# A change to a kernel

A Trainium2 kernel in raw Bass. Each change is traced through the code before it is run; then its result is given, and at the end why.

## The inputs

From the reference program:

~~~python
kernel_name = 'mk_seq_preln_d1_jaxref_r8_30298d'
_drawn_inputs = setup_inputs
def setup_inputs(seed: int=0):
    np.random.seed(seed)
    _w = jnp.asarray
    def _L0_attn_setup():
        import jax, jax.numpy as jnp
        import numpy as np
        D_MODEL = 128
        N_HEADS = 16
        D_HEAD = D_MODEL // N_HEADS
        B, L = (2, 256)
        key = jax.random.key(seed)
        ks = jax.random.split(key, 9)
        s = 1.0 / np.sqrt(D_MODEL)
        inp = {'x': jax.random.normal(ks[0], (B, L, D_MODEL), dtype=jnp.float32)}
        for i, name in enumerate(['wq', 'wk', 'wv', 'wo']):
            inp[name + '_w'] = jax.random.normal(ks[1 + 2 * i], (D_MODEL, D_MODEL), dtype=jnp.float32) * s
            inp[name + '_b'] = jax.random.normal(ks[2 + 2 * i], (D_MODEL,), dtype=jnp.float32) * 0.01
        return inp
    _L0_attn_in = _L0_attn_setup()
    def _L0_ffn_setup():
        import jax, jax.numpy as jnp
        import numpy as np
        NUM_EXPERTS = 8
        TOP_K = 2
        key = jax.random.key(seed)
        ks = jax.random.split(key, 6)
        B, S, D, H, E = (4, 128, 128, 256, NUM_EXPERTS)
        x = jax.random.normal(ks[0], (B, S, D), dtype=jnp.float32)
        Wg = jax.random.normal(ks[1], (D, E), dtype=jnp.float32) * 0.02
        W1 = jax.random.normal(ks[2], (E, D, H), dtype=jnp.float32) * 0.02
        b1 = jax.random.normal(ks[3], (E, H), dtype=jnp.float32) * 0.02
        W2 = jax.random.normal(ks[4], (E, H, D), dtype=jnp.float32) * 0.02
        b2 = jax.random.normal(ks[5], (E, D), dtype=jnp.float32) * 0.02
        return {'x': x, 'Wg': Wg, 'W1': W1, 'b1': b1, 'W2': W2, 'b2': b2}
    _L0_ffn_in = _L0_ffn_setup()
    _d = {'L0_attn_x': _L0_attn_in['x'], 'L0_attn_wq_w': _L0_attn_in['wq_w'], 'L0_attn_wq_b': _L0_attn_in['wq_b'], 'L0_attn_wk_w': _L0_attn_in['wk_w'], 'L0_attn_wk_b': _L0_attn_in['wk_b'], 'L0_attn_wv_w': _L0_attn_in['wv_w'], 'L0_attn_wv_b': _L0_attn_in['wv_b'], 'L0_attn_wo_w': _L0_attn_in['wo_w'], 'L0_attn_wo_b': _L0_attn_in['wo_b'], 'L0_ffn_Wg': _L0_ffn_in['Wg'], 'L0_ffn_W1': _L0_ffn_in['W1'], 'L0_ffn_b1': _L0_ffn_in['b1'], 'L0_ffn_W2': _L0_ffn_in['W2'], 'L0_ffn_b2': _L0_ffn_in['b2']}
    _x0 = _d['L0_attn_x']
    _d['L0_attn_x'] = jax.random.normal(jax.random.fold_in(jax.random.key(seed), 1), (8, 512, 128), dtype=_x0.dtype)
    del _x0
    return _d
def setup_inputs(seed=0):
    import zlib
    import numpy as np
    out = dict(_drawn_inputs(seed))
    spreads = {}
    factors = {'L0_attn_wq_b': 5.877,
     'L0_attn_wk_b': 8.0,
     'L0_attn_wv_b': 8.0,
     'L0_attn_wo_b': 200.0,
     'L0_ffn_Wg': 21.42,
     'L0_ffn_W1': 24.238,
     'L0_ffn_b1': 178.831,
     'L0_ffn_W2': 8.0,
     'L0_ffn_b2': 200.0}
    for name, (base, spread) in spreads.items():
        noise = np.random.default_rng([zlib.crc32(name.encode()), seed]).standard_normal(out[name].shape)
        drawn = base * np.exp(spread * noise) if base else spread * noise
        out[name] = jnp.asarray(drawn.astype(out[name].dtype))
    for name, factor in factors.items():
        out[name] = (out[name] * factor).astype(out[name].dtype)
    return out
~~~

## The kernel

This version passes the check below. Parts that the changes do not touch are left out, as marked.

~~~python
from contextlib import ExitStack
import concourse.bass as bass
from concourse import mybir
ALU = mybir.AluOpType
ACT = mybir.ActivationFunctionType
AX_X = mybir.AxisListType.X
F32 = mybir.dt.float32
BF16 = mybir.dt.bfloat16
I32 = mybir.dt.int32
U32 = mybir.dt.uint32
P = 128
HEADS = 16
DH = P // HEADS
EPS = 1e-5
def wait(eng, sem, value, most=None):
    if isinstance(value, int):
        value = value if most is None else min(value, most)
        if value <= 0:
            return
    eng.wait_ge(sem, value)
def tile_slots(stages, n_tiles):
    lags = [lag for lag, _ in stages]
    for s in range(min(lags), n_tiles + max(lags)):
        for lag, stage in stages:
            if 0 <= s - lag < n_tiles:
                stage(s - lag)
def preln_linear_attention_moe(nc, x, w_qkv, b_qkv, w_o, b_o, w_gate, w1, b1, w2, b2, out):
    B, L, D = x.shape
    E, _, H = w1.shape
    T = L // P
    N = B * T
    TOKENS = N * P
    HC = H // P
# ... lines 34 to 47 stand in the diff
    AHEAD = [range(0, T), range(T, 2 * T), range(2 * T, N)]
    assert D == P and T == 4 and H == HC * P
    with ExitStack() as ctx:
        def sb(name, shape, dt=F32):
# ... lines 52 to 69 stand in the diff
        bias_high = sb("bias_high", [P, 4 * D], BF16)
        bias_rest = sb("bias_rest", [P, 4 * D])
# ... lines 72 to 75 left out
        w1_sb = sb("w1_sb", [P, E * H])
        b1_col = sb("b1_col", [P, E * HC])
        w2_sb = sb("w2_sb", [P, HC, E * D])
        b2_rows = sb("b2_rows", [P, E * D])
# ... lines 80 to 85 stand in the diff
        first_log = sb("first_log", [P, 1])
        log1 = sb("log1", [P, N])
        log2 = sb("log2", [P, N])
        stats = sb("stats", [P, N, 6])
        mv = sb("mv", [P, N, 2])
        norm = sb("norm", [P, N, 2])
        back = sb("back", [P, N * K * D])
# ... lines 93 to 104 left out
        rows = sb("rows", [P, N, K, ROW])
# ... lines 106 to 112 left out
        top_i = sb("top_i", [P, T, E], U32)
        pick = sb("pick", [P, T, K, E])
# ... lines 115 to 137 stand in the diff
        ps_run = [ps[:, 2:4, :], ps[:, 4:6, :]]
        ps_qkv = ps[:, 0, 0:3 * D]
        ps_lg = ps[:, 0, 3 * D:3 * D + T * E].rearrange("p (t e) -> p t e", t=T)
        ps_state = ps[:, 1, 0:D]
        ps_expert = ps[:, 1, D:D + E]
        ps_T1 = ps[:, 6, 0:P]
        ps_qT = ps[:, 6, P:2 * P]
        ps_oT = ps[:, 6, 2 * P:3 * P]
# ... lines 146 to 155 stand in the diff
        w_qkv_in, w_o_in, w_g_in, w_ffn = sem("w_qkv_in"), sem("w_o_in"), sem("w_g_in"), sem("w_ffn")
        bias_in, bias_step, bias_done = sem("bias_in"), sem("bias_step"), sem("bias_done")
        eps_done, first_done = sem("eps_done"), sem("first_done")
        stats_raw, stats_done, log1_done, rstd_done, norm_done = sem("stats_raw"), sem("stats_done"), sem("log1_done"), sem("rstd_done"), sem("norm_done")
        xn_done, T1_done, xnT_done = sem("xn_done"), sem("T1_done"), sem("xnT_done")
        qkv_mm, qkv_done, qT_mm, qT_done = sem("qkv_mm"), sem("qkv_done"), sem("qT_mm"), sem("qT_done")
        outer_done, run_done, kv_done, state_done = sem("outer_done"), sem("run_done"), sem("kv_done"), sem("state_done")
        prod_done, o_done, oT_mm, oT_done = sem("prod_done"), sem("o_done"), sem("oT_mm"), sem("oT_done")
        att_mm, x2_done = sem("att_mm"), sem("x2_done")
        stats2_raw, stats2_done, log2_done, rstd2_done, norm2_done = (
            sem("stats2_raw"), sem("stats2_done"), sem("log2_done"), sem("rstd2_done"), sem("norm2_done"))
        rows_done, T2_done, xn2T_done, lg_mm = sem("rows_done"), sem("T2_done"), sem("xn2T_done"), sem("lg_mm")
        gmax_done, shift_done, exp_done, gsum_done = sem("gmax_done"), sem("shift_done"), sem("exp_done"), sem("gsum_done")
        expert_done, grec_done, top_done, topi_done = sem("expert_done"), sem("grec_done"), sem("top_done"), sem("topi_done")
# ... lines 170 to 176 stand in the diff
        return_done = [sem(f"return_done{t}") for t in range(G)]
        back_in = [sem(f"back_in{b}") for b in range(B)]
        first_added, both_added = sem("first_added"), sem("both_added")
        stored = sem("stored")
        b2_in, b2_step, b2_done = sem("b2_in"), sem("b2_step"), sem("b2_done")
        def tile(g):
# ... lines 183 to 190 stand in the diff
            return ap.rearrange("p (h a) -> p h a", h=HEADS)
        def bcast(ap):
            return ap.partition_broadcast(P)
# ... lines 194 to 201 stand in the diff
        def read(engine, numbers, most):
            return nc.values_load_multi_w_load_instructions(
                numbers, engines=[engine], min_val=0, max_val=most,
                skip_runtime_bounds_check_because="the table's steps bound them")[1]
        @block.sync
        def _(sp):
# ... lines 208 to 216 left out
            sp.dma_start(w1_sb[:, :].rearrange("d (e h) -> d e h", e=E), w1.rearrange("e d h -> d e h")).then_inc(w_ffn, 16)
            sp.dma_start(b1_col[:, :], b1).then_inc(w_ffn, 16)
            for c in range(HC):
                sp.dma_start(w2_sb[:, c, :].rearrange("p (e d) -> p e d", e=E),
                             w2[:, c * P:(c + 1) * P, :].rearrange("e p d -> p e d")).then_inc(w_ffn, 16)
            sp.wait_ge(b2_step, 1)
            for part in range(3):
# ... lines 224 to 247 stand in the diff
            pool.wait_ge(fills, 1)
            pool.affine_select(out=ident[:, :], in_=ident[:, :], compare_op=ALU.not_equal, fill=1.0,
                               base=0, pattern=[[-1, P]], channel_multiplier=1).then_inc(ident_done, 1)
            pool.wait_ge(fills, N_FILLS)
            pool.affine_select(out=causal[:, :], in_=causal[:, :], compare_op=ALU.is_ge, fill=0.0,
                               base=0, pattern=[[1, P]], channel_multiplier=-1).then_inc(masks_done, 1)
            hm = heads(headmask[:, :])
            pool.affine_select(out=hm, in_=hm, compare_op=ALU.is_ge, fill=0.0,
                               base=0, pattern=[[-DH, HEADS], [0, DH]], channel_multiplier=1).then_inc(masks_done, 1)
            pool.affine_select(out=earlier[:, :], in_=earlier[:, :], compare_op=ALU.is_ge, fill=0.0,
                               base=-1, pattern=[[1, P]], channel_multiplier=-1).then_inc(consts, 1)
            pool.wait_ge(masks_done, 2)
            pool.affine_select(out=hm, in_=hm, compare_op=ALU.is_ge, fill=0.0,
# ... lines 261 to 273 stand in the diff
                k = heads(qkv[:, g % QKV_RING, D:2 * D]).unsqueeze(2).to_broadcast([P, HEADS, DH, DH])
                v = heads(qkv[:, g % QKV_RING, 2 * D:3 * D]).unsqueeze(3).to_broadcast([P, HEADS, DH, DH])
                pool.tensor_tensor(outer[:, g % OUTER_RING, :].rearrange("p (h b a) -> p h b a", h=HEADS, b=DH), k, v,
# ... lines 277 to 287 stand in the diff
                wait(pool, chosen_done, g + 1)
                apart(pool)
# ... lines 290 to 299 stand in the diff
                    in_=y_sb[:, n % G, :], in_offset=None,
                    bounds_check=K * TOKENS - 1, oob_is_err=False).then_inc(return_done[n % G], 16)
            tile_slots([(0, send_back)], BLOCKS)
        @block.scalar
        def _(act):
# ... lines 305 to 311 left out
            def deviation1(n):
                own = AHEAD[n]
# ... lines 314 to 349 left out
            def rows_out(g):
                wait(act, norm2_done, g + 1)
                wait(act, x2_done, g + 1)
                act.activation(rows[:, g, :, 0:D], tile(g).unsqueeze(1).to_broadcast([P, K, D]), ACT.Identity,
                               bias=norm2[:, g, 1:2], scale=norm2[:, g, 0:1]).then_inc(rows_done, 1)
# ... lines 355 to 366 left out
                wait(act, lg_mm, g + 1 - RING)
                act.activation(xn2T[:, g % RING, :], ps_T2, ACT.Identity).then_inc(xn2T_done, 1)
# ... lines 369 to 380 stand in the diff
                act.activation(xT[:, n % W, :], ps_x[n % 2], ACT.Identity).then_inc(xT_done, 1)
# ... lines 382 to 390 stand in the diff
                act.dma_start(out_t[b], x_sb[:, b * T * D:(b + 1) * T * D].rearrange("p (t d) -> p t d", t=T)).then_inc(stored, 16)
        @block.vector
        def _(dve):
            dve.memset(bias_bc[:, :], 0.0).then_inc(bias_step, 1)
            dve.memset(eps[:, :], EPS).then_inc(eps_done, 1)
            dve.memset(ident[:, :], 0.0).then_inc(fills, 1)
# ... lines 397 to 407 stand in the diff
                own = range(b * T, (b + 1) * T)
                dve.wait_ge(x_in[b], 16)
                for g in own:
                    dve.bn_stats(stats[:, g, :], tile(g)).then_inc(stats_raw, 1)
                for g in own:
                    dve.wait_ge(stats_raw, g + 1)
                    dve.bn_aggr(mv[:, g, :], stats[:, g, :]).then_inc(stats_done, 1)
            def scale1_out(n):
                own = AHEAD[n]
# ... lines 417 to 463 left out
            def softmax_end(g):
# ... lines 465 to 486 left out
                for u in range(T):
                    dve.tensor_scalar(rows[:, g + 1 - T + u, :, D + 1], top[:, u, 0:K], grec[:, u:u + 1], None,
                                      ALU.mult).then_inc(chosen_done, 1)
                wait(dve, pick_done, b + 1)
                with nc.allow_low_precision("zero or one is exact in bfloat16"):
                    dve.tensor_reduce(picked[:, b, 0:T, :], pick[:, :, :, :].rearrange("p t k e -> p t e k"),
                                      AX_X, ALU.add).then_inc(picked_done, 1)
# ... lines 494 to 512 stand in the diff
            dve.tensor_copy(bias_high[:, :], bias_bc[:, :]).then_inc(bias_step, 1)
            dve.wait_ge(bias_step, 3)
            dve.tensor_tensor(bias_rest[:, :], bias_bc[:, :], bias_high[:, :], ALU.subtract).then_inc(bias_step, 1)
# ... lines 516 to 520 left out
            dve.tensor_tensor(bias_parts[64:65, :], bias_rest[64:65, :], bias_middle[64:65, :], ALU.subtract).then_inc(bias_done, 1)
            mean1_out(1)
            scale1_out(1)
# ... lines 524 to 592 stand in the diff
                dve.wait_ge(back_in[b], 16)
                dve.tensor_tensor(x2_b, x2_b, y_b[:, :, 0, :], ALU.add).then_inc(first_added, 1)
                dve.wait_ge(first_added, b + 1)
                dve.tensor_tensor(x2_b, x2_b, y_b[:, :, 1, :], ALU.add).then_inc(both_added, 1)
        @block.tensor
        def _(pe):
# ... lines 599 to 637 left out
            def o_transposed(g):
# ... lines 639 to 642 left out
                mm = pe.matmul(ps_oT, o_sb[:, g % RING, :], ident[:, :], start=True, stop=(g % T == 0))
                if g % T:
                    wait(pe, state_done, states(g))
                    mm = pe.matmul(ps_oT, state[:, g % T, :], qT[:, g % T, :], start=False, stop=True)
# ... lines 647 to 666 left out
            def rank(g):
                if g % T < T - 1:
# ... lines 669 to 677 stand in the diff
                for u in range(T - 1):
# ... lines 679 to 720 stand in the diff
           L0_attn_wo_w, L0_attn_wo_b, L0_ffn_Wg, L0_ffn_W1, L0_ffn_b1, L0_ffn_W2, L0_ffn_b2):
# ... lines 722 to 744 left out
~~~

## The check

Each version is built for the chip and then run in the instruction-level simulator with its race detector on. The run must end, and the outputs must be finite and agree with the reference within bounds. A version can fail by a data race, a semaphore race, a deadlock, NaN or inf, wrong values, a read of memory that it has not written, or a refusal by the build. The simulator fills memory that was never written with NaN and refuses most reads of bytes that still belong to an earlier tile. The race detector takes semaphore waits and drains, with what follows from them, as order. Queue order serves between TensorE's matmuls and transposes, except in the row-tile case below; on another engine it does not order a compute instruction's write after an earlier compute instruction's read, whatever the distance. It also counts as data races, when nothing orders them, two engines on one PSUM bank and 32-partition quadrant, reads included; two matmuls from different row tiles of one tiling mode into one bank and quadrant; and two Pool instructions in which different Q7 cores both read or both write the same 16 partitions, the cores being counted from each operand's start partition. A wait on an engine's compute instruction covers its earlier compute instructions. Most reads of SBUF or PSUM bytes last written under another tensor's name are refused, padding included.

## Change 1, to the kernel above

~~~diff
--- before.py
+++ after.py
@@ -34,14 +34,30 @@
     OUTER = D * DH
     K = 2
     ROW = D + 2
-    REGION = TOKENS + P
-    PAD_BLOCK = E * REGION
     NOWHERE = K * TOKENS
-    G = 16
+    HALF = P // 2
+    GROUPS = ((0, 6), (6, 8))
+    SEEN = GROUPS[0][1]
+    REGION = [(stop - first) * T * P + P for first, stop in GROUPS]
+    BASE = [0, E * REGION[0] + P]
+    PAD_BLOCK = [BASE[i] + E * REGION[i] for i in range(2)]
+    ROWS = PAD_BLOCK[1] + P
+    FULL = [(stop - first) * T * K for first, stop in GROUPS]
+    SPLIT = range(FULL[0], FULL[0] + E)
+    BLOCKS = FULL[0] + FULL[1] + E
+    FIRST_BLOCKS = FULL[0] + E // 2
+    TABLE = FULL[0] + FULL[1] + 2 * E
+    FULL_AT = [slice(0, FULL[0]), slice(FULL[0] + 2 * E, TABLE)]
+    HALF_AT = [slice(FULL[0], FULL[0] + E), slice(FULL[0] + E, FULL[0] + 2 * E)]
+    ALL_AT = [slice(0, FULL[0] + E), slice(FULL[0] + E, TABLE)]
+    G = 20
     W = 4
-    READ = 6
+    W1_RING = 8
+    READ = 16
     STATE_AFTER = 7
-    BLOCKS = (K * TOKENS + E * (P - 1)) // P
+    FIRST_TABLE_AFTER = 3
+    FINAL_AT = 4
+    assert FULL[0] % READ == 0 and 2 * E == READ and FULL[1] == READ and BLOCKS - FIRST_BLOCKS <= G
     RING = 4
     OUTER_RING = 3
     QKV_RING = 2 * T
@@ -52,18 +68,22 @@
             return ctx.enter_context(nc.sbuf_tensor(name, shape, dt))
         def sem(name):
             return ctx.enter_context(nc.semaphore(name))
-        dispatched = nc.dram_tensor("dispatched", [PAD_BLOCK + P, ROW], F32, kind="Internal").ap()
+        dispatched = nc.dram_tensor("dispatched", [ROWS, ROW], F32, kind="Internal").ap()
         returned = nc.dram_tensor("returned", [K * TOKENS, D], F32, kind="Internal").ap()
+        row_at = sb("row_at", [1, TABLE], I32)
+        w1_at = sb("w1_at", [1, TABLE], I32)
+        b1_at = sb("b1_at", [1, TABLE], I32)
+        w2_at = sb("w2_at", [1, TABLE], I32)
         ident = sb("ident", [P, P])
         causal = sb("causal", [P, P])
         earlier = sb("earlier", [P, P], BF16)
         ones = sb("ones", [P, P], BF16)
         headmask = sb("headmask", [P, P])
         expert_no = sb("expert_no", [P, E])
-        region_of = sb("region_of", [1, E])
-        region_h = sb("region_h", [P, E], BF16)
-        block_no = sb("block_no", [1, BLOCKS])
-        block_row = sb("block_row", [1, BLOCKS])
+        region_of = sb("region_of", [1, 2, E])
+        region_h = sb("region_h", [P, 2, E], BF16)
+        block_no = sb("block_no", [1, FULL[0]])
+        entry_row = sb("entry_row", [1, TABLE])
         padding = sb("padding", [P, ROW])
         wqkv_sb = sb("wqkv_sb", [P, 3 * D])
         bias_bc = sb("bias_bc", [P, 4 * D])
@@ -80,6 +100,7 @@
         b2_rest = sb("b2_rest", [P, E * D])
         b2_high = sb("b2_high", [P, E * D], BF16)
         b2_middle = sb("b2_middle", [P, E * D], BF16)
+        b2_low = b2_rows[:, 0:E * D // 2].bitcast(BF16)
         b2_parts = sb("b2_parts", [P, E * D], BF16)
         x_sb = sb("x_sb", [P, N * D])
         eps = sb("eps", [P, 1])
@@ -115,23 +136,28 @@
         picked = sb("picked", [P, B + 1, T + 1, E], BF16)
         place_of = sb("place_of", [P, T, K, E])
         slot = sb("slot", [P, N * K], I32)
-        cnt_i = sb("cnt_i", [1, E], I32)
-        end_row = sb("end_row", [1, E], I32)
-        n_blocks = sb("n_blocks", [1, E])
+        cnt = sb("cnt", [1, 2, E])
+        cnt_i = sb("cnt_i", [1, 2, E], I32)
+        part_i = sb("part_i", [1, 2, 2, E], I32)
+        part = sb("part", [1, 2, 2, E])
+        end_row = sb("end_row", [1, 2, E], I32)
         one_row = sb("one_row", [1, E])
-        end_block = sb("end_block", [1, E])
-        jump = sb("jump", [1, E])
-        past = sb("past", [1, BLOCKS, E])
-        skipped = sb("skipped", [1, BLOCKS, E])
-        row_f = sb("row_f", [1, BLOCKS])
-        expert_f = sb("expert_f", [1, BLOCKS])
-        row_at = sb("row_at", [1, BLOCKS], I32)
-        w1_at = sb("w1_at", [1, BLOCKS], I32)
-        b1_at = sb("b1_at", [1, BLOCKS], I32)
-        w2_at = sb("w2_at", [1, BLOCKS], I32)
+        end_full = sb("end_full", [1, 2, E])
+        clipped = sb("clipped", [1, 2, E + 1])
+        n_full = sb("n_full", [1, 2, E + 1])
+        first_row = sb("first_row", [1, 2])
+        n_moved = sb("n_moved", [1, 2, E])
+        n_half = sb("n_half", [1, 2, E])
+        end_half = sb("end_half", [1, 2, E])
+        jump = sb("jump", [1, 2, E])
+        half_jump = sb("half_jump", [1, 2, E])
+        past = sb("past", [1, TABLE, E])
+        skipped = sb("skipped", [1, TABLE, E])
+        row_f = sb("row_f", [1, TABLE])
+        expert_f = sb("expert_f", [1, TABLE])
         xt = sb("xt", [P, G, ROW])
         xT = sb("xT", [P, W, P])
-        w1_of = sb("w1_of", [P, W, H])
+        w1_of = back[:, SEEN * T * K * D:N * K * D].rearrange("p (w h) -> p w h", w=W1_RING)
         hT = sb("hT", [P, W, HC, P])
         y_sb = sb("y_sb", [P, G, D])
         ps = ctx.enter_context(nc.psum_tensor("ps", [P, 8, 512], F32))
@@ -146,10 +172,10 @@
         ps_T2 = ps[:, 6, 3 * P:4 * P]
         ps_att = ps[:, 7, 0:P]
         ps_place = ps[:, 7, P:P + T * E].rearrange("p (t e) -> p t e", t=T)
-        ps_cnt = ps[0:1, 7, P + T * E:P + T * E + E]
+        ps_cnt = [ps[0:1, 7, P + (T + i) * E:P + (T + 1 + i) * E] for i in range(2)]
         ps_x = [ps[:, u, 0:P] for u in range(2)]
         ps_h = [ps[:, 2 + u, 0:H] for u in range(2)]
-        ps_y = [ps[:, 4 + u, 0:D] for u in range(2)]
+        ps_y = [ps[:, 4 + u, 0:2 * D].rearrange("p (i d) -> p i d", i=2) for u in range(2)]
         passed, fills, ident_done, masks_done, ids_done, consts = (
             sem("passed"), sem("fills"), sem("ident_done"), sem("masks_done"), sem("ids_done"), sem("consts"))
         x_in = [sem(f"x_in{b}") for b in range(B)]
@@ -170,7 +196,10 @@
         chosen_done, pick_done, picked_done, before_done, place_mm = (
             sem("chosen_done"), sem("pick_done"), sem("picked_done"), sem("before_done"), sem("place_mm"))
         placeof_done, slot_done, dispatch_done = sem("placeof_done"), sem("slot_done"), sem("dispatch_done")
-        cnt_mm, table_step, end_row_done, table_done, pads_done = sem("cnt_mm"), sem("table_step"), sem("end_row_done"), sem("table_done"), sem("pads_done")
+        first_dispatch_done, cnt_done, table_zero = sem("first_dispatch_done"), sem("cnt_done"), sem("table_zero")
+        table_step = [sem(f"table_step{i}") for i in range(2)]
+        table_done = [sem(f"table_done{i}") for i in range(2)]
+        cnt_mm, end_row_done, pads_done = sem("cnt_mm"), sem("end_row_done"), sem("pads_done")
         xt_in = [sem(f"xt_in{t}") for t in range(G)]
         TX_done, xT_done, w1_done, h_mm, hT_done, y_mm, y_done = (
             sem("TX_done"), sem("xT_done"), sem("w1_done"), sem("h_mm"), sem("hT_done"), sem("y_mm"), sem("y_done"))
@@ -183,8 +212,21 @@
             return x_sb[:, g * P:(g + 1) * P]
         def states(g):
             return (T - 1) * (g // T) + g % T if g >= 0 else 0
-        def returns(t):
-            return (BLOCKS - t - 1) // G + 1
+        def returns(t, blocks):
+            return (blocks - t - 1) // G + 1
+        def pieces(n):
+            return n + min(max(n - SPLIT.start, 0), len(SPLIT))
+        def entries(n):
+            return range(pieces(n), pieces(n + 1))
+        def block_of(entry):
+            return next(n for n in range(BLOCKS) if entry in entries(n))
+        def loads(n):
+            return sum(len(entries(m)) for m in range(n % G, n + 1, G))
+        def rows_of(n, i):
+            return slice(i * HALF, (i + 1) * HALF) if n in SPLIT else slice(0, P)
+        def chunk(n):
+            first = pieces(n)
+            return range(first, first + READ) if first % READ == 0 else None
         def batches(g):
             return (g + 1) // T if g >= 0 else 0
         def heads(ap):
@@ -194,8 +236,8 @@
         x_t = x.rearrange("b (t p) d -> b p t d", p=P)
         out_t = out.rearrange("b (t p) d -> b p t d", p=P)
         back_t = returned.rearrange("(b p r) d -> b p (r d)", b=B, r=T * K)
-        N_FILLS = 6
-        N_CONSTS = 8
+        N_FILLS = 7
+        N_CONSTS = 13
         block = ctx.enter_context(nc.Block())
         def apart(eng):
             eng.sem_inc(passed, 1)
@@ -224,24 +266,43 @@
                 sp.dma_start(b2_rows[32 * part:32 * part + 1, :], b2.rearrange("(one n) -> one n", one=1)).then_inc(b2_in, 16)
             sp.wait_ge(consts, N_CONSTS)
             sp.wait_ge(fills, N_FILLS)
-            sp.dma_start(dispatched[PAD_BLOCK:PAD_BLOCK + P, :], padding[:, :]).then_inc(pads_done, 16)
-            sp.wait_ge(end_row_done, 1)
-            for row in read(mybir.EngineType.SP, end_row[0:1, 0:E], PAD_BLOCK):
-                sp.dma_start(dispatched[bass.ds(row, P), :], padding[:, :]).then_inc(pads_done, 16)
-            sp.wait_ge(table_done, 4)
-            sp.wait_ge(pads_done, 16 * (E + 1))
-            sp.wait_ge(dispatch_done, 16 * N * K)
+            for i in range(2):
+                sp.dma_start(dispatched[PAD_BLOCK[i]:PAD_BLOCK[i] + P, :], padding[:, :]).then_inc(pads_done, 16)
+            sp.wait_ge(b2_step, 6)
+            for part, piece in enumerate((b2_high, b2_middle, b2_low)):
+                sp.dma_start(b2_parts[32 * part:32 * part + 1, :], piece[32 * part:32 * part + 1, :]).then_inc(b2_done, 16)
+            def pad_regions(i):
+                sp.wait_ge(end_row_done, i + 1)
+                for row in read(mybir.EngineType.SP, end_row[0:1, i, 0:E], PAD_BLOCK[i]):
+                    sp.dma_start(dispatched[bass.ds(row, P), :], padding[:, :]).then_inc(pads_done, 16)
             row_of = {}
             def load_block(n):
-                if n % READ == 0:
-                    row_of.update(enumerate(read(mybir.EngineType.SP, row_at[0:1, n:min(n + READ, BLOCKS)], PAD_BLOCK), n))
+                own = chunk(n)
+                if own is not None:
+                    sp.wait_ge(table_done[1 if n >= SPLIT.start else 0], 5)
+                    row_of.update(zip(own, read(mybir.EngineType.SP, row_at[0:1, own.start:own.stop], PAD_BLOCK[1])))
                 wait(sp, return_done[n % G], 16 * (n // G))
-                sp.dma_start(xt[:, n % G, :], dispatched[bass.ds(row_of[n], P), :]).then_inc(xt_in[n % G], 16)
-            tile_slots([(0, load_block)], BLOCKS)
-            for t in range(G):
-                sp.wait_ge(return_done[t], 16 * returns(t))
-            for b in range(B):
-                sp.dma_start(back[:, b * T * K * D:(b + 1) * T * K * D], back_t[b]).then_inc(back_in[b], 16)
+                for i, entry in enumerate(entries(n)):
+                    part = rows_of(n, i)
+                    sp.dma_start(xt[part, n % G, :],
+                                 dispatched[bass.ds(row_of[entry], part.stop - part.start), :]).then_inc(xt_in[n % G], 16)
+            pad_regions(0)
+            sp.wait_ge(pads_done, 16 * (2 + E))
+            sp.wait_ge(first_dispatch_done, 16 * SEEN * T * K)
+            for n in range(G):
+                load_block(n)
+            pad_regions(1)
+            for n in range(G, FIRST_BLOCKS):
+                load_block(n)
+            sp.wait_ge(pads_done, 16 * (2 + 2 * E))
+            sp.wait_ge(dispatch_done, 16 * (N - SEEN * T) * K)
+            for n in range(FIRST_BLOCKS, BLOCKS):
+                load_block(n)
+            for (first, stop), blocks in zip(GROUPS, (FIRST_BLOCKS, BLOCKS)):
+                for t in range(G):
+                    sp.wait_ge(return_done[t], 16 * returns(t, blocks))
+                for b in range(first, stop):
+                    sp.dma_start(back[:, b * T * K * D:(b + 1) * T * K * D], back_t[b]).then_inc(back_in[b], 16)
             sp.wait_ge(stored, 16 * B)
         @block.gpsimd
         def _(pool):
@@ -261,13 +322,24 @@
                                base=DH - 1, pattern=[[DH, HEADS], [0, DH]], channel_multiplier=-1).then_inc(masks_done, 1)
             pool.iota(expert_no[:, :], pattern=[[1, E]], base=0, channel_multiplier=0,
                       allow_small_or_imprecise_dtypes=True).then_inc(consts, 1)
-            pool.iota(region_of[:, :], pattern=[[REGION, E]], base=0, channel_multiplier=0,
-                      allow_small_or_imprecise_dtypes=True).then_inc(consts, 1)
-            pool.iota(region_h[0:1, :], pattern=[[REGION, E]], base=0, channel_multiplier=0,
-                      allow_small_or_imprecise_dtypes=True).then_inc(consts, 1)
             pool.iota(rows[:, :, :, D:ROW].bitcast(I32).rearrange("p (b t) k c -> p b (t k) c", b=B),
                       pattern=[[T * P * K, B], [1, T * K], [0, ROW - D]], base=0,
                       channel_multiplier=T * K).then_inc(ids_done, 1)
+            def region_rows():
+                for i in range(2):
+                    pool.iota(region_of[:, i, :], pattern=[[REGION[i], E]], base=BASE[i], channel_multiplier=0,
+                              allow_small_or_imprecise_dtypes=True).then_inc(consts, 1)
+                    pool.iota(region_h[0:1, i, :], pattern=[[REGION[i], E]], base=0, channel_multiplier=0,
+                              allow_small_or_imprecise_dtypes=True).then_inc(consts, 1)
+            def entry_rows():
+                pool.iota(block_no[:, :], pattern=[[1, FULL[0]]], base=0, channel_multiplier=0,
+                          allow_small_or_imprecise_dtypes=True).then_inc(consts, 1)
+                for i in range(2):
+                    pool.iota(entry_row[:, FULL_AT[i]], pattern=[[P, FULL[i]]], base=BASE[i], channel_multiplier=0,
+                              allow_small_or_imprecise_dtypes=True).then_inc(consts, 1)
+                    pool.iota(entry_row[:, HALF_AT[i]], pattern=[[HALF, E]], base=BASE[i], channel_multiplier=0,
+                              allow_small_or_imprecise_dtypes=True).then_inc(consts, 1)
+                pool.memset(one_row[:, :], 1.0).then_inc(consts, 1)
             def outer_product(g):
                 wait(pool, qkv_done, g + 1)
                 wait(pool, run_done, g + 1 - OUTER_RING)
@@ -277,11 +349,22 @@
                                    ALU.mult).then_inc(outer_done, 1)
                 if g == 0:
                     pool.iota(padding[:, D:ROW].bitcast(I32), pattern=[[0, ROW - D]], base=NOWHERE, channel_multiplier=0).then_inc(consts, 1)
-                    pool.iota(block_no[:, :], pattern=[[1, BLOCKS]], base=0, channel_multiplier=0,
-                              allow_small_or_imprecise_dtypes=True).then_inc(consts, 1)
-                    pool.iota(block_row[:, :], pattern=[[P, BLOCKS]], base=0, channel_multiplier=0,
-                              allow_small_or_imprecise_dtypes=True).then_inc(consts, 1)
-                    pool.memset(one_row[:, :], 1.0).then_inc(consts, 1)
+                    region_rows()
+                if g == 1:
+                    entry_rows()
+            def split_bias(g):
+                if g == 8:
+                    pool.wait_ge(b2_in, 3 * 16)
+                    pool.tensor_copy(b2_high[:, :], b2_rows[:, :]).then_inc(b2_step, 1)
+                if g == 9:
+                    pool.wait_ge(b2_step, 3)
+                    pool.tensor_tensor(b2_rest[:, :], b2_rows[:, :], b2_high[:, :], ALU.subtract).then_inc(b2_step, 1)
+                if g == 10:
+                    pool.wait_ge(b2_step, 4)
+                    pool.tensor_copy(b2_middle[:, :], b2_rest[:, :]).then_inc(b2_step, 1)
+                if g == 11:
+                    pool.wait_ge(b2_step, 5)
+                    pool.tensor_tensor(b2_low[:, :], b2_rest[:, :], b2_middle[:, :], ALU.subtract).then_inc(b2_step, 1)
             def dispatch(g):
                 wait(pool, slot_done, batches(g - g % T + T - 1))
                 wait(pool, rows_done, g + 1)
@@ -290,10 +373,10 @@
                 for k in range(K):
                     pool.indirect_dma_start(
                         out=dispatched[:, :], out_offset=bass.IndirectOffsetOnAxis(ap=slot[:, g * K + k:g * K + k + 1], axis=0),
-                        in_=rows[:, g, k, :], in_offset=None).then_inc(dispatch_done, 16)
-            tile_slots([(16, dispatch), (0, outer_product)], N)
+                        in_=rows[:, g, k, :], in_offset=None).then_inc(first_dispatch_done if g < SEEN * T else dispatch_done, 16)
+            tile_slots([(16, dispatch), (0, outer_product), (0, split_bias)], N)
             def send_back(n):
-                wait(pool, y_done, n + 1)
+                wait(pool, y_done, pieces(n + 1))
                 apart(pool)
                 pool.indirect_dma_start(
                     out=returned[:, :], out_offset=bass.IndirectOffsetOnAxis(ap=xt[:, n % G, D:D + 1].bitcast(I32), axis=0),
@@ -369,12 +452,13 @@
             deviation1(0)
             tile_slots([(10, variance_log2), (12, exponentials), (10, scale2_out), (2, qkv_out), (11, xn2T_out), (1, xnT_out), (6, qT_out), (10, rows_out),
                         (0, normalize), (7, oT_out), (0, deviations_ahead)], N)
-            act.wait_ge(table_done, 3)
             act.wait_ge(w_ffn, (2 + HC) * 16)
             bias_at = {}
             def bias_registers(n):
-                if n % READ == 0:
-                    bias_at.update(enumerate(read(mybir.EngineType.Activation, b1_at[0:1, n:min(n + READ, BLOCKS)], (E - 1) * HC), n))
+                own = chunk(n)
+                if own is not None:
+                    act.wait_ge(table_done[1 if n >= SPLIT.start else 0], 5)
+                    bias_at.update(zip(own, read(mybir.EngineType.Activation, b1_at[0:1, own.start:own.stop], (E - 1) * HC)))
             def xT_out(n):
                 wait(act, TX_done, n + 1)
                 wait(act, h_mm, n + 1 - W)
@@ -382,9 +466,11 @@
             def hT_out(n):
                 wait(act, h_mm, n + 1)
                 wait(act, y_mm, n + 1 - W)
-                for c in range(HC):
-                    act.activation(hT[:, n % W, c, :], ps_h[n % 2][:, c * P:(c + 1) * P], ACT.Relu,
-                                   bias=b1_col[:, bass.ds(bias_at[n] + c, 1)]).then_inc(hT_done, 1)
+                for i, entry in enumerate(entries(n)):
+                    part = rows_of(n, i)
+                    for c in range(HC):
+                        act.activation(hT[:, n % W, c, part], ps_h[n % 2][:, c * P + part.start:c * P + part.stop], ACT.Relu,
+                                       bias=b1_col[:, bass.ds(bias_at[entry] + c, 1)]).then_inc(hT_done, 1)
             tile_slots([(1, xT_out), (3, hT_out), (-3, bias_registers)], BLOCKS)
             for b in range(B):
                 act.wait_ge(both_added, b + 1)
@@ -397,11 +483,15 @@
             dve.memset(causal[:, :], 1.0).then_inc(fills, 1)
             dve.memset(headmask[:, :], 1.0).then_inc(fills, 1)
             dve.memset(earlier[:, :], 1.0).then_inc(fills, 1)
-            dve.memset(region_h[:, :], 0.0).then_inc(fills, 1)
+            dve.memset(region_h[:, :, :], 0.0).then_inc(fills, 1)
             dve.memset(padding[:, :], 0.0).then_inc(fills, 1)
+            dve.wait_ge(fills, 5)
+            dve.memset(region_h[32:33, 1, :], float(BASE[1])).then_inc(fills, 1)
             dve.memset(ones[:, :], 1.0).then_inc(bias_done, 1)
             dve.memset(bias_parts[:, :], 0.0).then_inc(bias_step, 1)
             dve.memset(picked[:, 0, T, :], 0.0).then_inc(before_done, 1)
+            dve.memset(clipped[:, :, :], 0.0).then_inc(table_zero, 1)
+            dve.memset(n_full[:, :, :], 0.0).then_inc(table_zero, 1)
             dve.memset(b2_rows[:, :], 0.0).then_inc(b2_step, 1)
             dve.memset(b2_parts[:, :], 0.0).then_inc(b2_step, 1)
             def mean1_out(b):
@@ -494,19 +584,82 @@
                 wait(dve, picked_done, b + 1)
                 wait(dve, before_done, b + 1)
                 with nc.allow_low_precision("whole numbers up to 64 are exact in bfloat16"):
-                    dve.tensor_reduce(picked[:, b + 1, T, :], picked[:, b, :, :].rearrange("p t e -> p e t"),
+                    before = T if b == SEEN else T + 1
+                    dve.tensor_reduce(picked[:, b + 1, T, :], picked[:, b, 0:before, :].rearrange("p t e -> p e t"),
                                       AX_X, ALU.add).then_inc(before_done, 1)
             def places(g):
                 if g % T < T - 1:
                     return
                 b = g // T
                 wait(dve, place_mm, b + 1)
+                if b == SEEN - 1:
+                    dve.wait_ge(cnt_mm, 1)
+                    dve.tensor_copy(cnt[:, 0, :], ps_cnt[0]).then_inc(cnt_done, 1)
                 dve.tensor_tensor(place_of[:, :, :, :], pick[:, :, :, :], ps_place.unsqueeze(2).to_broadcast([P, T, K, E]),
                                   ALU.mult).then_inc(placeof_done, 1)
                 wait(dve, placeof_done, b + 1)
                 with nc.allow_low_precision("a single term of each sum is not zero"):
                     dve.tensor_reduce(slot[:, b * T * K:(b + 1) * T * K].rearrange("p (t k) -> p t k", t=T), place_of[:, :, :, :],
                                       AX_X, ALU.add).then_inc(slot_done, 1)
+            def first_table(g):
+                if g == N - 1:
+                    dve.wait_ge(consts, N_CONSTS)
+                    dve.wait_ge(table_zero, 2)
+                    table(0)
+            def final_table(n):
+                if n == FINAL_AT:
+                    dve.wait_ge(cnt_mm, 2)
+                    dve.tensor_copy(cnt[:, 1, :], ps_cnt[1]).then_inc(cnt_done, 1)
+                    table(1)
+            def over_entries(ap, count):
+                return ap.unsqueeze(1).to_broadcast([1, count, E])
+            def numbers(count):
+                return block_no[:, 0:count].unsqueeze(2).to_broadcast([1, count, E])
+            def table(i):
+                step, done = table_step[i], table_done[i]
+                full, half, own = FULL_AT[i], HALF_AT[i], ALL_AT[i]
+                dve.wait_ge(cnt_done, i + 1)
+                dve.tensor_tensor(end_row[:, i, :], cnt[:, i, :], region_of[0:1, i, :], ALU.add).then_inc(end_row_done, 1)
+                dve.tensor_scalar(cnt_i[:, i, :], cnt[:, i, :], float(HALF - 1), None, ALU.add).then_inc(step, 1)
+                dve.wait_ge(step, 1)
+                dve.tensor_scalar(part_i[:, i, 0, :], cnt_i[:, i, :], HALF.bit_length() - 1, None, ALU.arith_shift_right).then_inc(step, 1)
+                dve.tensor_scalar(part_i[:, i, 1, :], cnt_i[:, i, :], P.bit_length() - 1, None, ALU.arith_shift_right).then_inc(step, 1)
+                dve.wait_ge(step, 3)
+                dve.tensor_copy(part[:, i, :, :], part_i[:, i, :, :]).then_inc(step, 1)
+                dve.wait_ge(step, 4)
+                dve.tensor_tensor_scan(end_full[:, i, :], one_row[:, :], part[:, i, 1, :], 0.0, ALU.mult, ALU.add).then_inc(step, 1)
+                dve.wait_ge(step, 5)
+                dve.tensor_scalar(clipped[:, i, 1:E + 1], end_full[:, i, :], float(FULL[i]), None, ALU.min).then_inc(step, 1)
+                dve.wait_ge(step, 6)
+                dve.tensor_tensor(past[:, full, :], numbers(FULL[i]), over_entries(clipped[:, i, 1:E + 1], FULL[i]), ALU.is_ge).then_inc(step, 1)
+                dve.tensor_tensor(n_full[:, i, 0:E], clipped[:, i, 1:E + 1], clipped[:, i, 0:E], ALU.subtract).then_inc(step, 1)
+                dve.wait_ge(step, 8)
+                dve.scalar_tensor_tensor(out=n_half[:, i, :], in0=n_full[:, i, 0:E], scalar=-2.0, in1=part[:, i, 0, :],
+                                         op0=ALU.mult, op1=ALU.add).then_inc(step, 1)
+                dve.scalar_tensor_tensor(out=n_moved[:, i, :], in0=n_full[:, i, 1:E + 1], scalar=-2.0, in1=part[:, i, 0, :],
+                                         op0=ALU.mult, op1=ALU.add).then_inc(step, 1)
+                dve.tensor_scalar(jump[:, i, :], n_full[:, i, 0:E], -float(P), float(REGION[i]), ALU.mult, ALU.add).then_inc(step, 1)
+                dve.tensor_scalar(first_row[:, i:i + 1], n_full[:, i, 0:1], float(P), None, ALU.mult).then_inc(step, 1)
+                dve.wait_ge(step, 12)
+                dve.tensor_tensor_scan(end_half[:, i, :], one_row[:, :], n_half[:, i, :], 0.0, ALU.mult, ALU.add).then_inc(step, 1)
+                dve.tensor_scalar(half_jump[:, i, :], n_moved[:, i, :], -float(HALF), float(REGION[i]), ALU.mult, ALU.add).then_inc(step, 1)
+                dve.tensor_tensor(skipped[:, full, :], past[:, full, :], over_entries(jump[:, i, :], FULL[i]), ALU.mult).then_inc(step, 1)
+                dve.wait_ge(step, 14)
+                dve.tensor_tensor(past[:, half, :], numbers(E), over_entries(end_half[:, i, :], E), ALU.is_ge).then_inc(step, 1)
+                dve.wait_ge(step, 16)
+                dve.tensor_tensor(skipped[:, half, :], past[:, half, :], over_entries(half_jump[:, i, :], E), ALU.mult).then_inc(step, 1)
+                dve.tensor_reduce(expert_f[:, own], past[:, own, :], AX_X, ALU.add).then_inc(step, 1)
+                dve.wait_ge(step, 17)
+                dve.tensor_reduce(row_f[:, own], skipped[:, own, :], AX_X, ALU.add).then_inc(step, 1)
+                dve.wait_ge(step, 18)
+                for at, each in ((w1_at, H), (b1_at, HC), (w2_at, D)):
+                    dve.tensor_scalar(at[:, own], expert_f[:, own], float(E - 1), float(each), ALU.min, ALU.mult).then_inc(done, 1)
+                dve.wait_ge(step, 19)
+                dve.tensor_tensor(row_f[:, own], row_f[:, own], entry_row[:, own], ALU.add).then_inc(step, 1)
+                dve.wait_ge(step, 20)
+                dve.tensor_scalar(row_at[:, full], row_f[:, full], float(PAD_BLOCK[i]), None, ALU.min).then_inc(done, 1)
+                dve.tensor_scalar(row_at[:, half], row_f[:, half], first_row[:, i:i + 1], float(PAD_BLOCK[i]),
+                                  ALU.add, ALU.min).then_inc(done, 1)
             mean1_out(0)
             scale1_out(0)
             dve.wait_ge(bias_in, 6 * 16)
@@ -524,69 +677,31 @@
             for b in range(2, B):
                 mean1_out(b)
             dve.wait_ge(masks_done, 3)
-            dve.wait_ge(consts, 4)
+            dve.wait_ge(consts, 2)
             dve.tensor_copy(ps_expert, expert_no[:, :]).then_inc(expert_done, 1)
             tile_slots([(6, stats2_out), (6, mean2_out), (5, add_residual), (9, softmax_end), (1, attend_sum),
                         (8, softmax_start), (0, attend), (0, scales_ahead), (9, places), (6, shift2_out),
-                        (2, state_out)], N)
-            dve.wait_ge(consts, N_CONSTS)
-            steps = 0
-            def step(ins):
-                nonlocal steps
-                steps += 1
-                ins.then_inc(table_step, 1)
-                dve.wait_ge(table_step, steps)
-            dve.wait_ge(cnt_mm, 1)
-            dve.tensor_tensor(end_row[:, :], ps_cnt, region_of[0:1, :], ALU.add).then_inc(end_row_done, 1)
-            step(dve.tensor_scalar(cnt_i[:, :], ps_cnt, float(P - 1), None, ALU.add))
-            step(dve.tensor_scalar(cnt_i[:, :], cnt_i[:, :], P.bit_length() - 1, None, ALU.arith_shift_right))
-            step(dve.tensor_copy(n_blocks[:, :], cnt_i[:, :]))
-            step(dve.tensor_tensor_scan(end_block[:, :], one_row[:, :], n_blocks[:, :], 0.0, ALU.mult, ALU.add))
-            dve.tensor_tensor(past[:, :, :], block_no[:, :].unsqueeze(2).to_broadcast([1, BLOCKS, E]),
-                              end_block[:, :].unsqueeze(1).to_broadcast([1, BLOCKS, E]), ALU.is_ge).then_inc(table_step, 1)
-            dve.tensor_scalar(jump[:, :], n_blocks[:, :], -float(P), float(REGION), ALU.mult, ALU.add).then_inc(table_step, 1)
-            steps += 1
-            dve.wait_ge(table_step, steps)
-            dve.tensor_reduce(expert_f[:, :], past[:, :, :], AX_X, ALU.add).then_inc(table_step, 1)
-            steps += 1
-            dve.wait_ge(table_step, steps)
-            dve.tensor_tensor(skipped[:, :, :], past[:, :, :], jump[:, :].unsqueeze(1).to_broadcast([1, BLOCKS, E]),
-                              ALU.mult).then_inc(table_step, 1)
-            steps += 1
-            dve.wait_ge(table_step, steps)
-            dve.tensor_scalar(w1_at[:, :], expert_f[:, :], float(E - 1), float(H), ALU.min, ALU.mult).then_inc(table_done, 1)
-            dve.tensor_scalar(b1_at[:, :], expert_f[:, :], float(E - 1), float(HC), ALU.min, ALU.mult).then_inc(table_done, 1)
-            dve.tensor_scalar(w2_at[:, :], expert_f[:, :], float(E - 1), float(D), ALU.min, ALU.mult).then_inc(table_done, 1)
-            steps += 1
-            dve.wait_ge(table_step, steps)
-            step(dve.tensor_reduce(row_f[:, :], skipped[:, :, :], AX_X, ALU.add))
-            step(dve.tensor_tensor(row_f[:, :], row_f[:, :], block_row[:, :], ALU.add))
-            dve.tensor_scalar(row_at[:, :], row_f[:, :], float(PAD_BLOCK), None, ALU.min).then_inc(table_done, 1)
-            dve.wait_ge(table_done, 3)
+                        (2, state_out), (FIRST_TABLE_AFTER, first_table)], N)
             dve.wait_ge(w_ffn, (2 + HC) * 16)
-            dve.wait_ge(b2_in, 3 * 16)
-            dve.tensor_copy(b2_high[:, :], b2_rows[:, :]).then_inc(b2_step, 1)
-            dve.wait_ge(b2_step, 3)
-            dve.tensor_tensor(b2_rest[:, :], b2_rows[:, :], b2_high[:, :], ALU.subtract).then_inc(b2_step, 1)
-            dve.tensor_copy(b2_parts[0:1, :], b2_high[0:1, :]).then_inc(b2_done, 1)
-            dve.wait_ge(b2_step, 4)
-            dve.tensor_copy(b2_middle[:, :], b2_rest[:, :]).then_inc(b2_step, 1)
-            dve.wait_ge(b2_step, 5)
-            dve.tensor_copy(b2_parts[32:33, :], b2_middle[32:33, :]).then_inc(b2_done, 1)
-            dve.tensor_tensor(b2_parts[64:65, :], b2_rest[64:65, :], b2_middle[64:65, :], ALU.subtract).then_inc(b2_done, 1)
             w1_from = {}
             def registers(n):
-                if n % READ == 0:
-                    last = min(n + READ, BLOCKS)
-                    w1_from.update(enumerate(read(mybir.EngineType.DVE, w1_at[0:1, n:last], (E - 1) * H), n))
+                own = chunk(n)
+                if own is not None:
+                    dve.wait_ge(table_done[1 if n >= SPLIT.start else 0], 5)
+                    w1_from.update(zip(own, read(mybir.EngineType.DVE, w1_at[0:1, own.start:own.stop], (E - 1) * H)))
             def w1_out(n):
-                wait(dve, h_mm, n + 1 - W)
-                dve.tensor_copy(w1_of[:, n % W, :], w1_sb[:, bass.ds(w1_from[n], H)]).then_inc(w1_done, 1)
+                for entry in entries(n):
+                    if entry >= W1_RING:
+                        dve.wait_ge(h_mm, block_of(entry - W1_RING) + 1)
+                    dve.tensor_copy(w1_of[:, entry % W1_RING, :], w1_sb[:, bass.ds(w1_from[entry], H)]).then_inc(w1_done, 1)
             def y_out(n):
                 wait(dve, y_mm, n + 1)
                 wait(dve, return_done[n % G], 16 * (n // G))
-                dve.tensor_scalar(y_sb[:, n % G, :], ps_y[n % 2], xt[:, n % G, D + 1:D + 2], None, ALU.mult).then_inc(y_done, 1)
-            tile_slots([(5, y_out), (0, w1_out), (-3, registers)], BLOCKS)
+                for i, entry in enumerate(entries(n)):
+                    part = rows_of(n, i)
+                    dve.tensor_scalar(y_sb[part, n % G, :], ps_y[n % 2][part, i, :], xt[part, n % G, D + 1:D + 2], None,
+                                      ALU.mult).then_inc(y_done, 1)
+            tile_slots([(5, y_out), (0, w1_out), (0, final_table), (-3, registers)], BLOCKS)
             for b in range(B):
                 x2_b = x_sb[:, b * T * D:(b + 1) * T * D].rearrange("p (t d) -> p t d", t=T)
                 y_b = back[:, b * T * K * D:(b + 1) * T * K * D].rearrange("p (t k d) -> p t k d", t=T, k=K)
@@ -669,9 +784,9 @@
                     return
                 b = g // T
                 if b == 0:
-                    pe.wait_ge(consts, 4)
+                    pe.wait_ge(consts, N_CONSTS)
                 wait(pe, picked_done, b + 1)
-                wait(pe, before_done, b + 1)
+                wait(pe, before_done, b + 2 if b == SEEN - 1 else b + 1)
                 wait(pe, x2_done, g + 5, N)
                 wait(pe, placeof_done, b)
                 pe.matmul(ps_place, earlier[:, :], picked[:, b, 0:T, :], start=True, stop=False, skip_group_check=True)
@@ -679,42 +794,51 @@
                     pe.matmul(ps_place[:, u + 1:T, :], ones[:, :],
                               picked[:, b, u, :].unsqueeze(1).to_broadcast([P, T - 1 - u, E]),
                               start=False, stop=False, skip_group_check=True)
-                pe.matmul(ps_place, ones[:, :], picked[:, b, T, :].unsqueeze(1).to_broadcast([P, T, E]),
-                          start=False, stop=False, skip_group_check=True)
-                pe.matmul(ps_place, ones[:, :], region_h[:, :].unsqueeze(1).to_broadcast([P, T, E]),
+                if b != SEEN:
+                    pe.matmul(ps_place, ones[:, :], picked[:, b, T, :].unsqueeze(1).to_broadcast([P, T, E]),
+                              start=False, stop=False, skip_group_check=True)
+                pe.matmul(ps_place, ones[:, :], region_h[:, int(b >= SEEN), :].unsqueeze(1).to_broadcast([P, T, E]),
                           start=False, stop=True, skip_group_check=True).then_inc(place_mm, 1)
+                if b == SEEN - 1:
+                    pe.matmul(ps_cnt[0], ones[:, 0:1], picked[:, SEEN, T, :], start=True, stop=True).then_inc(cnt_mm, 1)
             pe.wait_ge(ident_done, 1)
             pe.wait_ge(w_qkv_in, 16)
             tile_slots([(3, running_sums), (11, gate), (5, q_transposed), (7, o_transposed), (5, sum_state), (1, project),
                         (0, transpose1), (10, transpose2), (7, project_out), (12, rank)], N)
             pe.wait_ge(before_done, B + 1)
             pe.wait_ge(placeof_done, B)
-            pe.matmul(ps_cnt, ones[:, 0:1], picked[:, B, T, :], start=True, stop=True).then_inc(cnt_mm, 1)
-            pe.wait_ge(table_done, 3)
+            pe.matmul(ps_cnt[1], ones[:, 0:1], picked[:, B, T, :], start=True, stop=True).then_inc(cnt_mm, 1)
             pe.wait_ge(w_ffn, (2 + HC) * 16)
             w2_from = {}
             def registers(n):
-                if n % READ == 0:
-                    w2_from.update(enumerate(read(mybir.EngineType.PE, w2_at[0:1, n:min(n + READ, BLOCKS)], (E - 1) * D), n))
+                own = chunk(n)
+                if own is not None:
+                    pe.wait_ge(table_done[1 if n >= SPLIT.start else 0], 5)
+                    w2_from.update(zip(own, read(mybir.EngineType.PE, w2_at[0:1, own.start:own.stop], (E - 1) * D)))
             def transpose_x(n):
-                pe.wait_ge(xt_in[n % G], 16 * (n // G + 1))
+                pe.wait_ge(xt_in[n % G], 16 * loads(n))
                 wait(pe, xT_done, n - 1)
                 pe.transpose(ps_x[n % 2], xt[:, n % G, 0:D], ident[:, :]).then_inc(TX_done, 1)
             def hidden(n):
                 wait(pe, xT_done, n + 1)
-                wait(pe, w1_done, n + 1)
-                wait(pe, hT_done, HC * (n - 1))
-                for c in range(HC):
-                    mm = pe.matmul(ps_h[n % 2][:, c * P:(c + 1) * P], w1_of[:, n % W, c * P:(c + 1) * P], xT[:, n % W, :],
-                                   start=True, stop=True)
+                wait(pe, w1_done, pieces(n + 1))
+                wait(pe, hT_done, HC * pieces(n - 1))
+                for i, entry in enumerate(entries(n)):
+                    part = rows_of(n, i)
+                    for c in range(HC):
+                        mm = pe.matmul(ps_h[n % 2][:, c * P + part.start:c * P + part.stop],
+                                       w1_of[:, entry % W1_RING, c * P:(c + 1) * P], xT[:, n % W, part], start=True, stop=True)
                 mm.then_inc(h_mm, 1)
             def output(n):
-                wait(pe, hT_done, HC * (n + 1))
-                wait(pe, y_done, n - 1)
-                for c in range(HC):
-                    pe.matmul(ps_y[n % 2], hT[:, n % W, c, :], w2_sb[:, c, bass.ds(w2_from[n], D)], start=(c == 0), stop=False)
-                wait(pe, b2_done, 3)
-                pe.matmul(ps_y[n % 2], ones[:, :], b2_parts[:, bass.ds(w2_from[n], D)], start=False, stop=True).then_inc(y_mm, 1)
+                wait(pe, hT_done, HC * pieces(n + 1))
+                wait(pe, y_done, pieces(n - 1))
+                wait(pe, b2_done, 3 * 16)
+                for i, entry in enumerate(entries(n)):
+                    for c in range(HC):
+                        pe.matmul(ps_y[n % 2][:, i, :], hT[:, n % W, c, :], w2_sb[:, c, bass.ds(w2_from[entry], D)],
+                                  start=(c == 0), stop=False)
+                    mm = pe.matmul(ps_y[n % 2][:, i, :], ones[:, :], b2_parts[:, bass.ds(w2_from[entry], D)], start=False, stop=True)
+                mm.then_inc(y_mm, 1)
             tile_slots([(2, hidden), (0, transpose_x), (4, output), (-3, registers)], BLOCKS)
 _OUT = (8, 512, 128)
 def kernel(L0_attn_x, L0_attn_wq_w, L0_attn_wq_b, L0_attn_wk_w, L0_attn_wk_b, L0_attn_wv_w, L0_attn_wv_b,
~~~

### Trace

**Step 1: the diff, hunk by hunk.**
- Constants: two groups of batches, two region sizes, full and half table entries, G 20, READ 16, W1_RING 8.
- Tensors: larger `dispatched`; table rows sized TABLE; `region_h` and `region_of` doubled; `b2_low` overlays `b2_rows`; `w1_of` overlays `back`; new count and half tables.
- PSUM: two `ps_cnt` slices in bank 7; `ps_y` is two D-wide halves.
- Semaphores: `first_dispatch_done`, `cnt_done`, `table_zero`, paired `table_step` and `table_done`.
- Helpers: `pieces`, `entries`, `loads`, `chunk`. N_FILLS is 7 and N_CONSTS is 13.
- SP: b2 part DMAs, two padding passes, early loads, early back loads.
- Pool: new iotas, `split_bias`, split dispatch semaphore.
- ACT: per-entry bias.
- DVE: `region_h` row 32, `table(0)` in the main loop, `table(1)` in the tail, w1 ring, partial `y_out`.
- PE: first count matmul, per-entry hidden and output.

**Step 2: numbers.** REGION is [3200, 1152], BASE [0, 25728], PAD_BLOCK [25600, 34944], ROWS 35072. FULL is [48, 16], SPLIT 48..55, BLOCKS 72, FIRST_BLOCKS 52, TABLE 80. The assert holds: 48 % 16 = 0, 2E = 16, FULL[1] = 16, 72 - 52 = 20. `pieces(48)` = 48, `pieces(52)` = 56, `pieces(56)` = 64, `pieces(72)` = 80. `chunk` is set at n = 0, 16, 32, 48 and 56, and the five reads cover entries 0..79.

**Step 3: do the fills and constants add up?** DVE fills: ident 1, causal 2, headmask 3, earlier 4, region_h 5, padding 6, region_h row 32 7. The last waits `fills, 5`, so it follows the full memset. Pool consts: earlier, expert_no, padding iota (3), four region iotas (7), block_no (8), four entry rows (12), one_row (13). DVE's wait for 2 covers `expert_no`. Pool's region iotas follow fills 7.

**Step 4: is `region_h` exact in bfloat16?** 3200e = 128·25e, with 25·7 = 175; 1152e = 128·9e; BASE[1] = 128·201. All fit eight significant bits. The ones matmul adds rows 0 and 32 in fp32, so the second group's base arrives exactly.

**Step 5: running counts.** At b = 5, `picked[:, 6, T, :]` becomes the first group's total, making `before_done` 7. PE waits b + 2 = 7 before the count matmul. At b = 6 the reduction takes only 0:T and `rank` omits the T term, so the second group starts at zero. b = 7 adds only batch 6. Both counts are right.

**Step 6: bank 7.** `ps_cnt[0]` is written after `place_mm`. Could DVE read place while PE writes the count? DVE waits `cnt_mm, 1` before its copy and before the place multiply. The following `placeof_done` covers the copy too. The lines where `project_out` waits are omitted; the old place read needed that protection too, and nothing printed shows what it is. `ps_cnt[1]` waits `placeof_done, B`. Its start flag clears bits only after complete groups.

**Step 7: does the earlier table let PE reuse banks too soon?** `table(0)` runs at DVE slot 34, but PE first waits `placeof_done, B`, raised at slot 40 after the softmax work of g = 31. DVE's remaining main-loop work touches SBUF only. PE therefore cannot overwrite a bank DVE still reads.

**Step 8: table semaphores.** Steps: 1; 3; 4; 5; 6; 8; four more to 12; three to 15; half past 16; half skipped 17; expert reduction 18; row reduction 19; addition 20. Wait 14 covers `end_half` (13), wait 17 covers `skipped`, wait 18 covers `expert_f`. Done totals 5: three offsets and two row writes. `table_zero` covers `clipped[0]` and `n_full[E]`.

**Step 9: table arithmetic.** For cnt = 128q + r, the shifts give ceil(cnt/64) halves, and q or q+1 fulls with a round-up only for r > 64. Unclipped, each expert has zero or one half. Clipped, halves total at most floor((6144+504)/64) - 96 = 7; for group two floor((2048+504)/64) - 32 = 7. Eight entries suffice. The `half_jump` sum telescopes: expert e's half k lands at BASE + e·REGION + 128·n_full[e] + 64k. Entries beyond all experts are clamped to PAD_BLOCK[i]. Reads overrun cnt by less than 128 rows, which `pad_regions` fills. The maximum end, 7·3200 + 3072 + 128 = 25600, stays in the region.

**Step 10: SP order.** Blocks 0..19 need table 0 and the first dispatch, 24·2·16 = 768. `pad_regions(1)` needs `table(1)`, reached at DVE slot 4, before `y_out(0)` at slot 5; it needs only `cnt_mm` 2, issued before PE's tail. No cycle appears. `load_block(48)` waits `table_done[1]`, and DVE order puts entries 48..55 before that. Blocks 48..51 hold only first-group halves. Group-two dispatches write rows from 25728 up, disjoint from these reads.

**Step 11: can a later return satisfy SP's first-group wait?** For t = 0 the wait is 48. Block 60 could supply the next 16, but its load waited for 48 already. For t = 12 the wait is 32, and block 52's load waited for 32. No ambiguity. Back loads 0..5 read token rows of batches 0..5; later returns write batches 6 and 7.

**Step 12: `w1_of` over `back`.** Columns 6144..8191 hold 8·256 words. DVE reuses an entry after `h_mm` of its block: entry 8 waits for 1, entries 62 and 63 for 52, and PE's hidden(51) at slot 53 needs only w1 entries already written. Loads of batches 6 and 7 follow all 72 returns, thus all matmuls. The tensor name is the same. Whether lines 93 to 104 overlay `back` is not shown.

**Step 13: split blocks.** n = 48 uses `xt` slot 8; `loads` is 1 + 1 + 2 = 4, so the wait is 64, the full count. `hidden` writes columns 0:64 and 64:128 per c. ACT raises `hT_done` four times, matching HC·pieces. Output completes group i = 0 before i = 1 starts in the bank, so the flag clearing does no harm. `y_out` reads partitions 0:64 of half 0 and 64:128 of half 1; these are legal starts. Pool waits `pieces(n+1)`.

**Step 14: b2.** Steps 1 and 2 are DVE memsets, 3 to 6 Pool. Pool's first increment needs `b2_in` 48, after step 1; wait 3 requires all three increments. `b2_low` is 512 fp32 words seen as 1024 bfloat16, overwritten after step 5, when both `b2_rows` readers have finished. The SP DMAs do not cast and raise 48, which PE awaits.

**Step 15: space and registers.** `xt` adds 2080 bytes, `y_sb` 2048, and `w1_of` frees 4096; the other tables are small, and the total cannot be formed. Sixteen values per read raises live registers to about 19 or 20 per engine; the Trainium skill does not state a limit.

**Step 16: weighing.** No fault follows from the printed lines. The riskiest new access is the `back` load over `w1_of`, closed by `sp.wait_ge(return_done[t], 16 * returns(t, blocks))`. Register pressure and hidden lines remain as doubts. The forecast is a pass.

Verdict before the run: it passes the check (chance of passing: 80 in 100).

### Result

The version passed the check. It also gave the right result on a Trainium2 chip.

## Why change 1 passed

A near version failed with a data race:

~~~text
RaceCondition: Serialization hazard (Pool instruction with Q7 core 2 writing SBUF partitions 32-47 then Pool instruction with Q7 core 0 writing SBUF partitions 32-47): the earlier instruction is Pool instruction #14 and engine Pool is only synchronized with Pool instructions through #8 when the current instruction issues; two Q7 cores both reading, or both writing, the same 16 SBUF partitions at the same time can corrupt data and hang the Pool engine (seen on trn2 hardware). Make the Pool engine wait for the earlier instruction's completion before it issues the current one.
Earlier instruction:
[cut]
~~~

From that version to this one:

~~~diff
--- before.py
+++ after.py
@@ -237,6 +237,6 @@
         out_t = out.rearrange("b (t p) d -> b p t d", p=P)
         back_t = returned.rearrange("(b p r) d -> b p (r d)", b=B, r=T * K)
-        N_FILLS = 6
-        N_CONSTS = 14
+        N_FILLS = 7
+        N_CONSTS = 13
         block = ctx.enter_context(nc.Block())
         def apart(eng):
@@ -332,6 +332,4 @@
                     pool.iota(region_h[0:1, i, :], pattern=[[REGION[i], E]], base=0, channel_multiplier=0,
                               allow_small_or_imprecise_dtypes=True).then_inc(consts, 1)
-                pool.iota(region_h[32:33, 1, :], pattern=[[0, E]], base=BASE[1], channel_multiplier=0,
-                          allow_small_or_imprecise_dtypes=True).then_inc(consts, 1)
             def entry_rows():
                 pool.iota(block_no[:, :], pattern=[[1, FULL[0]]], base=0, channel_multiplier=0,
@@ -488,4 +486,6 @@
             dve.memset(region_h[:, :, :], 0.0).then_inc(fills, 1)
             dve.memset(padding[:, :], 0.0).then_inc(fills, 1)
+            dve.wait_ge(fills, 5)
+            dve.memset(region_h[32:33, 1, :], float(BASE[1])).then_inc(fills, 1)
             dve.memset(ones[:, :], 1.0).then_inc(bias_done, 1)
             dve.memset(bias_parts[:, :], 0.0).then_inc(bias_step, 1)
@@ -641,5 +641,5 @@
                 dve.tensor_scalar(jump[:, i, :], n_full[:, i, 0:E], -float(P), float(REGION[i]), ALU.mult, ALU.add).then_inc(step, 1)
                 dve.tensor_scalar(first_row[:, i:i + 1], n_full[:, i, 0:1], float(P), None, ALU.mult).then_inc(step, 1)
-                dve.wait_ge(step, 10)
+                dve.wait_ge(step, 12)
                 dve.tensor_tensor_scan(end_half[:, i, :], one_row[:, :], n_half[:, i, :], 0.0, ALU.mult, ALU.add).then_inc(step, 1)
                 dve.tensor_scalar(half_jump[:, i, :], n_moved[:, i, :], -float(HALF), float(REGION[i]), ALU.mult, ALU.add).then_inc(step, 1)
~~~

The easiest place to break was row 32 of `region_h`, which carries the second group's base. Here Vector writes it: `dve.wait_ge(fills, 5)` puts it after the full memset, and `dve.memset(region_h[32:33, 1, :], float(BASE[1]))` raises `fills` to 7. Pool waits for `N_FILLS` = 7 before the later `consts` increments, and PE waits for `N_CONSTS` = 13 before its first `rank` matmuls, so the row is ordered before PE reads it. Its value, 25728 = 128·201, is exact in bfloat16.

In the near version Pool wrote that row with an `iota` on `region_h[32:33, 1, :]`. The deciding rule comes from the check's description and the message: Q7 cores are counted from the operand's start partition, and two cores writing the same 16 partitions need a completion wait between the instructions. Starting at 32, core 0 writes partitions 32-47. An operand of 128 partitions starting at 0 has core 2 write them. The message says Pool was synchronized only through #8 while the earlier instruction was #14. It does not name #14's line; likely it is a full-height `iota`, such as the one into `rows` or `padding`. The remaining region iotas start at partition 0, so their cores match. Moving the row to Vector also explains the counts 7 and 13. The near version differs in one more line: its `dve.wait_ge(step, 10)` did not cover the write of `jump` (step 11), which the multiply into `skipped` reads; the message does not report that, and this version waits for 12.

The trace in hindsight. The forecast was right. Step 3 came nearest: it counted the row-32 memset as fill 7 and placed Pool's region iotas after it. One estimate is false: step 15's 19 or 20 live registers per engine is too low for PE. When PE reads the last sixteen values, ahead of block 56, the outputs of blocks 50 to 55 are still to come with two entries each, so 28 values are live. The other steps hold. The gap is that no step tested Pool's operands for differing start partitions, the hazard that broke the near version. Recounted and correct: 13 constants, `before_done` 7, five table reads, 768 for the first dispatch, and waits 48 and 32 for slots 0 and 12. Step 6 left `project_out`'s wait open and step 12 a possible overlay in left-out lines; the passing run settles both for the checker. Step 15's doubts about registers and space did not come true: the version was built.

To carry over. When a change adds a Pool write that starts at a partition other than 0, list the earlier and the later Pool instructions that no wait or drain orders against it, and check that no different Q7 core, counted from each operand's start, writes the same 16 partitions.
